# Start-up sign pipeline for x: ScalarE casts x to bf16 ahead of the PE transpose, and VectorE takes the signs while draining PSUM

A Trainium2 kernel in raw Bass, reviewed for correctness before it was run.

## The reference

~~~python
import numpy as np
import jax
import jax.numpy as jnp
def _softmax(x, axis=-1):
    return jax.nn.softmax(x, axis=axis)
def _gelu(x):
    return jax.nn.gelu(x, approximate=True)
def _silu(x):
    return jax.nn.silu(x)
def _sigmoid(x):
    return jax.nn.sigmoid(x)
def _layernorm(x, axis=-1, eps=1e-05):
    m = jnp.mean(x, axis=axis, keepdims=True)
    v = jnp.var(x, axis=axis, keepdims=True)
    return (x - m) / jnp.sqrt(v + eps)
def _scatter_add(tgt, idx, src, axis=0):
    return tgt.at[idx].add(src)
def _segment_sum(src, seg, n):
    return jax.ops.segment_sum(src, seg, n)
kernel_name = 'mk_adj_resnorm_d1_adj_r2_64b2d9'
def setup_inputs(seed: int=0):
    np.random.seed(seed)
    _w = jnp.asarray
    def _rec_inputs():
        import jax
        import jax.numpy as jnp
        _gk = jax.random.key(seed)
        x = -0.0002928 + 1 * jax.random.normal(jax.random.fold_in(_gk, 1), (8192, 256), jnp.float32)
        _a = jax.random.bernoulli(jax.random.fold_in(_gk, 2), 0.000244141, (8192, 8192))
        _a = jnp.logical_or(_a, jnp.eye(8192, dtype=bool))
        _af = _a.astype(jnp.float32)
        _af = _af * jax.random.uniform(jax.random.fold_in(_gk, 3), (8192, 8192), jnp.float32, 0.05, 1)
        adj = _af
        return (x, adj)
    x, adj = _rec_inputs()
    def _L0_gnn_setup():
        import jax, jax.numpy as jnp
        import numpy as np
        def _bin_sign(v):
            return jnp.sign(v)
        def _bin_sign_z(v):
            return jnp.maximum(jnp.sign(v), 0.0)
        key = jax.random.key(seed)
        k1, k2, k3 = jax.random.split(key, 3)
        N, D_IN, D_OUT = (4096, 256, 256)
        x = jax.random.normal(k1, (N, D_IN), dtype=jnp.float32)
        support = jax.random.uniform(k2, (N, N), dtype=jnp.float32)
        weight = jax.random.normal(k3, (D_OUT, D_IN), dtype=jnp.float32)
        return {'x': x, 'support': support, 'weight': weight}
    _L0_gnn_all = _L0_gnn_setup()
    _L0_gnn_in = {k: v for k, v in _L0_gnn_all.items() if k in ('weight',)}
    del _L0_gnn_all
    return {'x': x, 'adj': adj, 'L0_gnn_weight': _L0_gnn_in['weight']}
def reference(x, adj, L0_gnn_weight):
    import jax
    import jax.numpy as jnp
    def _L0_gnn_ref(x, support, weight):
        import jax, jax.numpy as jnp
        import numpy as np
        def _bin_sign(v):
            return jnp.sign(v)
        def _bin_sign_z(v):
            return jnp.maximum(jnp.sign(v), 0.0)
        bw = _bin_sign(weight)
        ba = _bin_sign_z(x)
        xw = ba @ bw.T
        out = support @ xw
        return jax.nn.relu(out)
    x = _layernorm(x + _L0_gnn_ref(x, adj, L0_gnn_weight), axis=-1)
    return x
_drawn_inputs = setup_inputs
def setup_inputs(seed=0):
    import zlib
    import numpy as np
    out = dict(_drawn_inputs(seed))
    spreads = {}
    factors = {}
    for name, (base, spread) in spreads.items():
        noise = np.random.default_rng([zlib.crc32(name.encode()), seed]).standard_normal(out[name].shape)
        drawn = base * np.exp(spread * noise) if base else spread * noise
        out[name] = jnp.asarray(drawn.astype(out[name].dtype))
    for name, factor in factors.items():
        out[name] = (out[name] * factor).astype(out[name].dtype)
    return out
~~~

## The kernel before

This version passed the check below.

~~~python
import concourse.bass as bass
from concourse import mybir
from contextlib import ExitStack
P = 128
Q = 32
G = P // Q
BANK = 512
def build(nc, x, adj, w, out):
    f32, f32r, bf16 = mybir.dt.float32, mybir.dt.float32r, mybir.dt.bfloat16
    ALU = mybir.AluOpType
    ACT = mybir.ActivationFunctionType
    N, D = x.shape
    MB = BANK
    NT = MB // Q
    MT = MB // P
    NBLK = N // MB
    DH = D // P
    SLOTS = 4
    CH = 8
    KC = N // CH
    KG = KC // G
    KB = KG // Q
    NCHUNK = NBLK * CH
    UK = 2
    UE = UK * MB
    UPC = KB // UK
    UB = CH * UPC
    UNITS = NBLK * UB
    RING = 6
    V_UNITS = 10
    TP = 4
    EPS = 1e-5
    GK = 4
    GROUPS = CH * KB // GK
    UPG = GK // UK
    STEP_BUFS = 2
    BACK_AT = 4
    PIECES = [(NBLK - 1, range(0, MT // 2)), (NBLK, range(MT // 2, MT))]
    kinds = ["V" if n * V_UNITS % UB < V_UNITS else "P" for n in range(UB)] * NBLK
    before = {k: [0] * (UNITS + 1) for k in "PV"}
    for n, kind in enumerate(kinds):
        for k in "PV":
            before[k][n + 1] = before[k][n] + (k == kind)
    assert "VV" not in "".join(kinds) and kinds[-1] == "P"
    def ordinal(n):
        return before[kinds[n]][n]
    X_PIECES = [(0, GK), (GK, GK)] + [(c * KB, KB) for c in range(1, CH)]
    def piece_of_group(g):
        return g if g < KB // GK else g * GK // KB + 1
    adj_v = adj.rearrange("(b t i) (c g k) -> b c g i t k", t=NT, i=Q, c=CH, g=G)
    x_turn = x.rearrange("(c g b j) d -> c g j b d", c=CH, g=G, b=KB)
    x_rows = x.rearrange("(b m p) d -> b p m d", m=MT, p=P)
    out_rows = out.rearrange("(b m p) d -> b p m d", m=MT, p=P)
    w_rows = w.rearrange("(a p) i -> p a i", p=P)
    ctx = ExitStack()
    with ctx:
        def sb(name, shape, dt):
            return ctx.enter_context(nc.sbuf_tensor(name, shape, dt))
        def sem(name):
            return ctx.enter_context(nc.semaphore(name))
        with nc.sbuf_tensor("x_sb", [P, CH * KB, D], f32) as x_sb:
            pass
        xw = sb("xw", [P, CH * KB, D], f32r)
        raw = sb("raw", [P, SLOTS, NT * KG], f32)
        turned = sb("turned", [P, TP, UE], f32)
        hi = sb("hi", [P, RING, UE], f32r)
        lo = sb("lo", [P, RING, UE], f32r)
        rows = sb("rows", [P, MT, D], f32)
        relu = sb("relu", [P, DH, MB], f32)
        ident = sb("ident", [P, P], f32)
        ident_b = sb("ident_b", [P, P], bf16)
        stats = sb("stats", [P, MT, 6], f32)
        mv = sb("mv", [P, MT, 2], f32)
        std = sb("std", [P, MT], f32)
        rstd = sb("rstd", [P, MT], f32)
        shift = sb("shift", [P, MT], f32)
        eps = sb("eps", [P, 1], f32)
        warm = sb("warm", [P, 1], f32)
        flat = [t.rearrange("p a b -> p (a b)") for t in (relu[:], rows[:])]
        step_x = flat[0].bitcast(bf16).rearrange("p (s k d) -> p s k d", s=STEP_BUFS, k=GK)
        step_xT = flat[1].bitcast(bf16).rearrange("p (s k a n) -> p s k a n", s=2, k=GK, a=DH)
        w_sb, w_neg = (flat[1][:, i * DH * D:(i + 1) * DH * D].rearrange("p (a i) -> p a i", a=DH) for i in range(2))
        sign_w = sb("sign_w", [P, DH, D], bf16)
        sign_wT = sb("sign_wT", [P, DH, D], bf16)
        ps = ctx.enter_context(nc.psum_tensor("ps", [P, 8 * BANK], f32))
        acc = [[ps[:, (2 * h + a) * BANK:(2 * h + a + 1) * BANK] for a in range(DH)] for h in range(2)]
        back = ps[:, 6 * BANK:8 * BANK].rearrange("p (m d) -> p m d", m=MT)
        turned_v = ps[:, 4 * BANK:6 * BANK]
        ps_xw = ps[:, 2 * BANK:4 * BANK].rearrange("p (k d) -> p k d", k=GK)
        ps_xT = [ps[:, b * BANK:(b + 1) * BANK].bitcast(bf16).rearrange("p (k a n) -> p k a n", k=GK, a=DH)
                 for b in (6, 7)]
        ps_wT = ps[:, 4 * BANK:5 * BANK].bitcast(bf16)[:, 0:DH * D].rearrange("p (a d) -> p a d", a=DH)
        w_loaded = sem("w_loaded")
        x_loaded = [sem(f"x_loaded{i}") for i in range(len(X_PIECES))]
        halves_loaded = [sem(f"halves_loaded{i}") for i in range(2)]
        adj_loaded = [sem(f"adj_loaded{s}") for s in range(SLOTS)]
        rows_loaded = sem("rows_loaded")
        rows_stored = sem("rows_stored")
        zeroed = sem("zeroed")
        eps_set = sem("eps_set")
        idents_made = sem("idents_made")
        w_negs = sem("w_negs")
        signs_made = sem("signs_made")
        signs_turned = sem("signs_turned")
        signs_copied = sem("signs_copied")
        steps_made = sem("steps_made")
        steps_turned = sem("steps_turned")
        steps_copied = sem("steps_copied")
        xw_made = sem("xw_made")
        xw_copied = sem("xw_copied")
        units_turned = sem("units_turned")
        his_made = sem("his_made")
        p_los_made = sem("p_los_made")
        v_los_made = sem("v_los_made")
        units_used = sem("units_used")
        first_halves = sem("first_halves")
        relus_made = sem("relus_made")
        relus_turned = sem("relus_turned")
        sums_made = sem("sums_made")
        stats_made = sem("stats_made")
        mvs_made = sem("mvs_made")
        stds_made = sem("stds_made")
        rstds_made = sem("rstds_made")
        shifts_made = sem("shifts_made")
        blocks_done = sem("blocks_done")
        last_piece_done = sem("last_piece_done")
        block = ctx.enter_context(nc.Block())
        LOWER, UPPER = range(0, G // 2), range(G // 2, G)
        def raw_view(ch):
            return raw[:, ch % SLOTS, :].rearrange("p (t k) -> p t k", t=NT)
        def start_chunk(eng, ch, quadrants):
            for g in quadrants:
                eng.dma_start(raw_view(ch)[g * Q:(g + 1) * Q],
                              adj_v[ch // CH, ch % CH, g]).then_inc(adj_loaded[ch % SLOTS], 16)
        def start_half(eng, i, quadrants):
            k0, k1 = i * KG // 2, (i + 1) * KG // 2
            for g in quadrants:
                eng.dma_start(raw_view(0)[g * Q:(g + 1) * Q, :, k0:k1],
                              adj_v[0, 0, g, :, :, k0:k1]).then_inc(halves_loaded[i], 16)
        def start_x(eng, i, quadrants):
            first, count = X_PIECES[i]
            c, k = first // KB, first % KB
            for g in quadrants:
                eng.dma_start(x_sb[g * Q:(g + 1) * Q, first:first + count],
                              x_turn[c, g, :, k:k + count]).then_inc(x_loaded[i], 16)
        def issue_at(ch, half):
            early = 4 + 2 * half if ch < CH else max(CH + 3 - ch, 0) + half
            return max(UPC * (ch - SLOTS + 1) + early, 0)
        def x_at(c, half):
            return max(UPC * c - 9 + 2 * half, 0)
        @block.sync
        def _(sp):
            sp.dma_start(w_sb, w_rows).then_inc(w_loaded, 16)
            for i in range(2):
                start_x(sp, i, LOWER)
                start_half(sp, i, LOWER)
            def load_chunk(ch):
                if ch >= SLOTS:
                    sp.wait_ge(units_turned, (ch - SLOTS + 1) * UPC)
                start_chunk(sp, ch, LOWER)
            def store_rows(b):
                sp.wait_ge(blocks_done, b + 1)
                sp.dma_start(out_rows[b], rows[:]).then_inc(rows_stored, 16)
            def load_rows(b):
                if b == 0:
                    sp.wait_ge(xw_made, GROUPS)
                else:
                    sp.wait_ge(rows_stored, b * 16)
                sp.dma_start(rows[:], x_rows[b]).then_inc(rows_loaded, 16)
            start_x(sp, 2, LOWER)
            load_chunk(1)
            for c in range(2, CH):
                for half in range(2):
                    sp.wait_ge(units_turned, x_at(c, half) + 1)
                    start_x(sp, c + 1, LOWER[half:half + 1])
                    sp.wait_ge(units_turned, issue_at(c, half) + 1)
                    start_chunk(sp, c, LOWER[half:half + 1])
            for b in range(1, NBLK):
                for c in range(CH):
                    load_chunk(b * CH + c)
                    if c == 2 and b >= 2:
                        store_rows(b - 2)
                    if c == 3:
                        load_rows(b - 1)
            store_rows(NBLK - 2)
            load_rows(NBLK - 1)
            for b, ms in PIECES:
                if b == NBLK - 1:
                    sp.wait_ge(blocks_done, NBLK)
                else:
                    sp.wait_ge(last_piece_done, 1)
                sp.dma_start(out_rows[NBLK - 1, :, ms[0]:ms[-1] + 1],
                             rows[:, ms[0]:ms[-1] + 1]).then_inc(rows_stored, 16)
            sp.wait_ge(rows_stored, (NBLK - 1 + len(PIECES)) * 16)
        @block.gpsimd
        def _(pool):
            pool.memset(eps[:], EPS).then_inc(eps_set, 1)
            pool.memset(ident[:], 0.0).then_inc(zeroed, 1)
            pool.memset(ident_b[:], 0.0).then_inc(zeroed, 1)
            pool.wait_ge(zeroed, 2)
            for m in (ident, ident_b):
                pool.affine_select(out=m[:], in_=m[:], compare_op=ALU.not_equal, fill=1.0, base=0,
                                   pattern=[[-1, P]], channel_multiplier=1).then_inc(idents_made, 1)
            for n in range(UNITS):
                if kinds[n] == "P":
                    pool.wait_ge(his_made, n + 1)
                    pool.tensor_tensor(lo[:, n % RING], turned[:, ordinal(n) % TP], hi[:, n % RING].bitcast(f32),
                                       ALU.subtract).then_inc(p_los_made, 1)
        @block.scalar
        def _(act):
            def copy_step(n):
                act.wait_ge(steps_turned, n + 1)
                if n >= 2:
                    act.wait_ge(xw_made, n - 1)
                act.activation(step_xT[:, n % 2], ps_xT[n % 2], ACT.Copy).then_inc(steps_copied, 1)
            def copy_xw(n):
                act.wait_ge(xw_made, n + 1)
                act.activation(xw[:, n * GK:(n + 1) * GK], ps_xw, ACT.Copy).then_inc(xw_copied, 1)
            def make_hi(n):
                act.wait_ge(units_turned, n + 1)
                if n >= RING:
                    act.wait_ge(units_used, n - RING + 1)
                src = turned[:, ordinal(n) % TP] if kinds[n] == "P" else turned_v
                act.activation(hi[:, n % RING], src, ACT.Copy).then_inc(his_made, 1)
            def make_relu(b):
                act.wait_ge(first_halves, b + 1)
                if b:
                    act.wait_ge(relus_turned, b * MT)
                for a in range(DH):
                    if a == 1:
                        act.wait_ge(units_used, (b + 1) * UB)
                    act.activation(relu[:, a], acc[b % 2][a], ACT.Relu).then_inc(relus_made, 1)
            def make_std(n, ms):
                act.wait_ge(mvs_made, n + 1)
                act.activation(std[:, ms], mv[:, ms, 1], ACT.Sqrt, bias=eps[:]).then_inc(stds_made, 1)
            def normalise(n, m, last):
                act.wait_ge(shifts_made, n + 1)
                done = act.activation(rows[:, m], rows[:, m], ACT.Identity,
                                      bias=shift[:, m:m + 1], scale=rstd[:, m:m + 1])
                if last:
                    done.then_inc(blocks_done, 1)
            def ending(b, u):
                if u == RING - 1:
                    make_relu(b)
                if u == 18:
                    make_std(b, slice(0, MT))
                if 22 <= u < 22 + MT:
                    normalise(b, u - 22, u - 22 == MT - 1)
            act.wait_ge(eps_set, 1)
            act.activation(warm[:], eps[:], ACT.Copy)
            for i in range(2):
                start_x(act, i, UPPER)
                start_half(act, i, UPPER)
            start_x(act, 2, UPPER)
            start_chunk(act, 1, UPPER)
            for n in range(UNITS):
                make_hi(n)
                if n == 0:
                    copy_step(1)
                for c in range(2, CH):
                    for half in range(2):
                        if n == x_at(c, half):
                            start_x(act, c + 1, UPPER[half:half + 1])
                for ch in range(2, NCHUNK):
                    for half in range(2):
                        if n == issue_at(ch, half):
                            start_chunk(act, ch, UPPER[half:half + 1])
                if n < UB:
                    g = n // UPG
                    if n % UPG and g >= 1:
                        copy_xw(g)
                    if n % UPG and 1 <= g < GROUPS - 1:
                        copy_step(g + 1)
                else:
                    ending(n // UB - 1, n % UB)
            make_relu(NBLK - 1)
            for n, ms in PIECES:
                make_std(n, slice(ms[0], ms[-1] + 1))
            n, ms = PIECES[0]
            for m in ms:
                normalise(n, m, m == ms[-1])
        @block.vector
        def _(dve):
            dve.wait_ge(w_loaded, 16)
            dve.tensor_scalar(w_neg, w_sb, 0.0, None, ALU.is_lt).then_inc(w_negs, 1)
            dve.wait_ge(w_negs, 1)
            dve.scalar_tensor_tensor(out=sign_w[:], in0=w_sb, scalar=0.0, in1=w_neg,
                                     op0=ALU.is_gt, op1=ALU.subtract).then_inc(signs_made, 1)
            def make_step(n):
                dve.wait_ge(x_loaded[piece_of_group(n)], G * 16)
                if n >= STEP_BUFS:
                    dve.wait_ge(steps_turned, n - STEP_BUFS + 1)
                dve.tensor_scalar(step_x[:, n % STEP_BUFS], x_sb[:, n * GK:(n + 1) * GK], 0.0, None,
                                  ALU.is_gt).then_inc(steps_made, 1)
            def turn(n):
                ch, u = n // UPC, n % UPC
                if ch == 0:
                    if u % 2 == 0:
                        dve.wait_ge(halves_loaded[u // 2], G * 16)
                elif u == 0:
                    dve.wait_ge(adj_loaded[ch % SLOTS], (ch // SLOTS + (ch % SLOTS > 0)) * G * 16)
                if kinds[n] == "P":
                    dst = turned[:, ordinal(n) % TP]
                    if ordinal(n) >= TP:
                        dve.wait_ge(p_los_made, ordinal(n) - TP + 1)
                else:
                    dst = turned_v
                    if n == 0:
                        dve.wait_ge(signs_copied, 1)
                    else:
                        dve.wait_ge(v_los_made, ordinal(n))
                src = raw[:, ch % SLOTS, :].rearrange("p (t k j) -> p k t j", t=NT, j=Q)[:, u * UK:(u + 1) * UK]
                dve.transpose(dst.rearrange("p (k t j) -> p k t j", k=UK, j=Q), src).then_inc(units_turned, 1)
            def make_lo(n):
                dve.wait_ge(his_made, n + 1)
                dve.tensor_tensor(lo[:, n % RING], turned_v[:, :],
                                  hi[:, n % RING].bitcast(f32), ALU.subtract).then_inc(v_los_made, 1)
            def add_rows(ms):
                dve.tensor_tensor(rows[:, ms], back[:, ms], rows[:, ms], ALU.add).then_inc(sums_made, 1)
            def make_stats(n, m):
                dve.wait_ge(sums_made, n + 1)
                dve.bn_stats(stats[:, m], rows[:, m]).then_inc(stats_made, 1)
            def make_mv(m):
                return dve.bn_aggr(mv[:, m], stats[:, m])
            def make_rstd(n, ms):
                dve.wait_ge(stds_made, n + 1)
                dve.reciprocal(rstd[:, ms], std[:, ms]).then_inc(rstds_made, 1)
            def make_shift(n, ms):
                dve.wait_ge(rstds_made, n + 1)
                dve.scalar_tensor_tensor(out=shift[:, ms], in0=mv[:, ms, 0], scalar=-1.0, in1=rstd[:, ms],
                                         op0=ALU.mult, op1=ALU.mult).then_inc(shifts_made, 1)
            def ending(b, u):
                whole = slice(0, MT)
                if u == 13:
                    dve.wait_ge(relus_turned, (b + 1) * MT)
                    dve.wait_ge(rows_loaded, (b + 1) * 16)
                    add_rows(whole)
                if u == 14:
                    for m in range(MT):
                        make_stats(b, m)
                if u == 15:
                    dve.wait_ge(stats_made, (b + 1) * MT)
                if u == 16:
                    for m in range(MT):
                        last = make_mv(m)
                    last.then_inc(mvs_made, 1)
                if u == 20:
                    make_rstd(b, whole)
                if u == 21:
                    make_shift(b, whole)
            make_step(0)
            dve.wait_ge(signs_turned, 1)
            dve.tensor_copy(sign_wT[:], ps_wT).then_inc(signs_copied, 1)
            dve.wait_ge(steps_turned, 1)
            dve.tensor_copy(step_xT[:, 0], ps_xT[0]).then_inc(steps_copied, 1)
            dve.wait_ge(xw_made, 1)
            dve.tensor_copy(xw[:, 0:GK], ps_xw).then_inc(xw_copied, 1)
            for n in range(UNITS):
                turn(n)
                if n == 0:
                    make_step(1)
                if n and kinds[n - 1] == "V":
                    make_lo(n - 1)
                c = n // UPC + 1
                if n % UPC == UPC - 1 and c < CH:
                    for g in range(c * KB // GK, (c + 1) * KB // GK):
                        make_step(g)
                if n >= UB:
                    ending(n // UB - 1, n % UB)
            dve.wait_ge(rows_loaded, NBLK * 16)
            for n, ms in PIECES:
                dve.wait_ge(relus_turned, (NBLK - 1) * MT + ms[-1] + 1)
                add_rows(slice(ms[0], ms[-1] + 1))
                for m in ms:
                    make_stats(n, m)
                dve.wait_ge(stats_made, (NBLK - 1) * MT + ms[-1] + 1)
                for m in ms:
                    last = make_mv(m)
                last.then_inc(mvs_made, 1)
            n, ms = PIECES[0]
            make_rstd(n, slice(ms[0], ms[-1] + 1))
            make_shift(n, slice(ms[0], ms[-1] + 1))
            n, ms = PIECES[1]
            make_rstd(n, slice(ms[0], ms[-1] + 1))
            dve.wait_ge(rstds_made, n + 1)
            for m in ms:
                last = dve.tensor_scalar(rows[:, m], rows[:, m], mv[:, m, 0:1], rstd[:, m:m + 1],
                                         ALU.subtract, ALU.mult)
            last.then_inc(last_piece_done, 1)
        @block.tensor
        def _(pe):
            pe.wait_ge(idents_made, 2)
            pe.wait_ge(signs_made, 1)
            for a in range(DH):
                for i in range(DH):
                    last = pe.transpose(ps_wT[:, i, a * P:(a + 1) * P], sign_w[:, a, i * P:(i + 1) * P], ident_b[:])
            last.then_inc(signs_turned, 1)
            def turn_step(n):
                pe.wait_ge(steps_made, n + 1)
                if n >= 2:
                    pe.wait_ge(steps_copied, n - 1)
                for k in range(GK):
                    for i in range(DH):
                        last = pe.transpose(ps_xT[n % 2][:, k, i], step_x[:, n % STEP_BUFS, k, i * P:(i + 1) * P],
                                            ident_b[:])
                last.then_inc(steps_turned, 1)
            def make_xw(n):
                pe.wait_ge(steps_copied, n + 1)
                if n >= 1:
                    pe.wait_ge(xw_copied, n)
                for k in range(GK):
                    for i in range(DH):
                        last = pe.matmul(ps_xw[:, k], step_xT[:, n % 2, k, i], sign_wT[:, i],
                                         start=(i == 0), stop=(i == DH - 1))
                last.then_inc(xw_made, 1)
            def use_unit(n):
                b, u = n // UB, n % UB
                if b == 0 and u % UPG == 0:
                    pe.wait_ge(xw_copied, u // UPG + 1)
                if u == 0 and b >= 2:
                    pe.wait_ge(relus_made, (b - 1) * DH)
                pe.wait_ge(p_los_made if kinds[n] == "P" else v_los_made, ordinal(n) + 1)
                def product(k, a, part):
                    step = u * UK + k
                    return pe.matmul(acc[b % 2][a], xw[:, step, a * P:(a + 1) * P],
                                     part[:, n % RING, k * MB:(k + 1) * MB],
                                     start=(step == 0 and part is hi), stop=(step == CH * KB - 1 and part is lo))
                if u == UB - 1:
                    for a in range(DH):
                        for k in range(UK):
                            for part in (hi, lo):
                                last = product(k, a, part)
                        if a == 0:
                            last.then_inc(first_halves, 1)
                else:
                    for k in range(UK):
                        for a in range(DH):
                            for part in (hi, lo):
                                last = product(k, a, part)
                last.then_inc(units_used, 1)
            def turn_back(b):
                if b:
                    pe.wait_ge(sums_made, b)
                for a in range(DH):
                    pe.wait_ge(relus_made, b * DH + a + 1)
                    for m in range(MT):
                        last = pe.transpose(back[:, m, a * P:(a + 1) * P], relu[:, a, m * P:(m + 1) * P],
                                            ident[:])
                        if a == DH - 1:
                            last.then_inc(relus_turned, 1)
            turn_step(0)
            pe.wait_ge(signs_copied, 1)
            make_xw(0)
            turn_step(1)
            for n in range(UNITS):
                use_unit(n)
                if n < UB and n % UPG == 0:
                    g = n // UPG
                    if g + 1 < GROUPS:
                        make_xw(g + 1)
                    if g + 2 < GROUPS:
                        turn_step(g + 2)
                if n >= UB and n % UB == BACK_AT:
                    turn_back(n // UB - 1)
            turn_back(NBLK - 1)
_INS = ['x', 'adj', 'L0_gnn_weight']
_OUTS = [((8192, 256), 'float32')]
def kernel(**inputs):
    import numpy as _np
    import concourse.bacc as _bacc
    from concourse import mybir as _mybir
    from concourse.bass_utils import run_bass_kernel_spmd as _run
    nc = _bacc.Bacc("TRN2", target_bir_lowering=False, num_devices=1)
    arrays, args = {}, []
    for name in _INS:
        a = _np.ascontiguousarray(inputs[name])
        arrays[f"in_{name}_dram"] = a
        args.append(nc.dram_tensor(f"in_{name}_dram", a.shape, _mybir.dt.from_np(a.dtype), kind="ExternalInput").ap())
    for i, (shape, dtype) in enumerate(_OUTS):
        dt = _mybir.dt.from_np(_np.dtype(dtype))
        args.append(nc.dram_tensor(f"out_{i}_dram", shape, dt, kind="ExternalOutput").ap())
    build(nc, *args)
    r = _run(nc, [arrays], core_ids=[0])
    got = tuple(r.results[0][f"out_{i}_dram"] for i in range(len(_OUTS)))
    return got[0]
~~~

## The change

The change rebalances the first block, where the signs of `x` are turned and multiplied by the weight signs. ScalarE now casts each group of `x` from fp32 to bf16 in `cast`. TensorE transposes the cast values, and VectorE compares them with zero as it drains PSUM in `make_step`. VectorE handles one group at a time at spread-out units, instead of comparing fp32 groups in bunches, and the very first cast stays on VectorE to shorten the start.

~~~diff
--- before.py
+++ after.py
@@ -76,9 +76,9 @@
         shift = sb("shift", [P, MT], f32)
         eps = sb("eps", [P, 1], f32)
         warm = sb("warm", [P, 1], f32)
         flat = [t.rearrange("p a b -> p (a b)") for t in (relu[:], rows[:])]
-        step_x = flat[0].bitcast(bf16).rearrange("p (s k d) -> p s k d", s=STEP_BUFS, k=GK)
+        cast_x = flat[0].bitcast(bf16).rearrange("p (s k d) -> p s k d", s=STEP_BUFS, k=GK)
         step_xT = flat[1].bitcast(bf16).rearrange("p (s k a n) -> p s k a n", s=2, k=GK, a=DH)
         w_sb, w_neg = (flat[1][:, i * DH * D:(i + 1) * DH * D].rearrange("p (a i) -> p a i", a=DH) for i in range(2))
         sign_w = sb("sign_w", [P, DH, D], bf16)
         sign_wT = sb("sign_wT", [P, DH, D], bf16)
@@ -102,11 +102,11 @@
         w_negs = sem("w_negs")
         signs_made = sem("signs_made")
         signs_turned = sem("signs_turned")
         signs_copied = sem("signs_copied")
+        casts_made = sem("casts_made")
+        casts_turned = sem("casts_turned")
         steps_made = sem("steps_made")
-        steps_turned = sem("steps_turned")
-        steps_copied = sem("steps_copied")
         xw_made = sem("xw_made")
         xw_copied = sem("xw_copied")
         units_turned = sem("units_turned")
         his_made = sem("his_made")
@@ -207,13 +207,14 @@
                     pool.tensor_tensor(lo[:, n % RING], turned[:, ordinal(n) % TP], hi[:, n % RING].bitcast(f32),
                                        ALU.subtract).then_inc(p_los_made, 1)
         @block.scalar
         def _(act):
-            def copy_step(n):
-                act.wait_ge(steps_turned, n + 1)
-                if n >= 2:
-                    act.wait_ge(xw_made, n - 1)
-                act.activation(step_xT[:, n % 2], ps_xT[n % 2], ACT.Copy).then_inc(steps_copied, 1)
+            def cast(n):
+                act.wait_ge(x_loaded[piece_of_group(n)], G * 16)
+                if n >= STEP_BUFS:
+                    act.wait_ge(casts_turned, n - STEP_BUFS + 1)
+                act.activation(cast_x[:, n % STEP_BUFS], x_sb[:, n * GK:(n + 1) * GK],
+                               ACT.Copy).then_inc(casts_made, 1)
             def copy_xw(n):
                 act.wait_ge(xw_made, n + 1)
                 act.activation(xw[:, n * GK:(n + 1) * GK], ps_xw, ACT.Copy).then_inc(xw_copied, 1)
             def make_hi(n):
@@ -252,12 +253,13 @@
                 start_x(act, i, UPPER)
                 start_half(act, i, UPPER)
             start_x(act, 2, UPPER)
             start_chunk(act, 1, UPPER)
+            cast(1)
             for n in range(UNITS):
                 make_hi(n)
                 if n == 0:
-                    copy_step(1)
+                    cast(2)
                 for c in range(2, CH):
                     for half in range(2):
                         if n == x_at(c, half):
                             start_x(act, c + 1, UPPER[half:half + 1])
@@ -268,10 +270,10 @@
                 if n < UB:
                     g = n // UPG
                     if n % UPG and g >= 1:
                         copy_xw(g)
-                    if n % UPG and 1 <= g < GROUPS - 1:
-                        copy_step(g + 1)
+                    if n % UPG and 3 <= g + 2 < GROUPS:
+                        cast(g + 2)
                 else:
                     ending(n // UB - 1, n % UB)
             make_relu(NBLK - 1)
             for n, ms in PIECES:
@@ -286,13 +288,12 @@
             dve.wait_ge(w_negs, 1)
             dve.scalar_tensor_tensor(out=sign_w[:], in0=w_sb, scalar=0.0, in1=w_neg,
                                      op0=ALU.is_gt, op1=ALU.subtract).then_inc(signs_made, 1)
             def make_step(n):
-                dve.wait_ge(x_loaded[piece_of_group(n)], G * 16)
-                if n >= STEP_BUFS:
-                    dve.wait_ge(steps_turned, n - STEP_BUFS + 1)
-                dve.tensor_scalar(step_x[:, n % STEP_BUFS], x_sb[:, n * GK:(n + 1) * GK], 0.0, None,
-                                  ALU.is_gt).then_inc(steps_made, 1)
+                dve.wait_ge(casts_turned, n + 1)
+                if n >= 2:
+                    dve.wait_ge(xw_made, n - 1)
+                dve.tensor_scalar(step_xT[:, n % 2], ps_xT[n % 2], 0.0, None, ALU.is_gt).then_inc(steps_made, 1)
             def turn(n):
                 ch, u = n // UPC, n % UPC
                 if ch == 0:
                     if u % 2 == 0:
@@ -347,25 +348,24 @@
                 if u == 20:
                     make_rstd(b, whole)
                 if u == 21:
                     make_shift(b, whole)
-            make_step(0)
+            dve.wait_ge(x_loaded[0], G * 16)
+            dve.tensor_copy(cast_x[:, 0], x_sb[:, 0:GK]).then_inc(casts_made, 1)
             dve.wait_ge(signs_turned, 1)
             dve.tensor_copy(sign_wT[:], ps_wT).then_inc(signs_copied, 1)
-            dve.wait_ge(steps_turned, 1)
-            dve.tensor_copy(step_xT[:, 0], ps_xT[0]).then_inc(steps_copied, 1)
+            make_step(0)
             dve.wait_ge(xw_made, 1)
             dve.tensor_copy(xw[:, 0:GK], ps_xw).then_inc(xw_copied, 1)
             for n in range(UNITS):
                 turn(n)
-                if n == 0:
-                    make_step(1)
                 if n and kinds[n - 1] == "V":
                     make_lo(n - 1)
-                c = n // UPC + 1
-                if n % UPC == UPC - 1 and c < CH:
-                    for g in range(c * KB // GK, (c + 1) * KB // GK):
-                        make_step(g)
+                g = n // UPG
+                if n < UB and n % UPG == 0 and g % 2:
+                    make_step(g)
+                if n < UB and n % UPC == UPC - 1 and g + 1 < GROUPS:
+                    make_step(g + 1)
                 if n >= UB:
                     ending(n // UB - 1, n % UB)
             dve.wait_ge(rows_loaded, NBLK * 16)
             for n, ms in PIECES:
@@ -395,18 +395,18 @@
                 for i in range(DH):
                     last = pe.transpose(ps_wT[:, i, a * P:(a + 1) * P], sign_w[:, a, i * P:(i + 1) * P], ident_b[:])
             last.then_inc(signs_turned, 1)
             def turn_step(n):
-                pe.wait_ge(steps_made, n + 1)
+                pe.wait_ge(casts_made, n + 1)
                 if n >= 2:
-                    pe.wait_ge(steps_copied, n - 1)
+                    pe.wait_ge(steps_made, n - 1)
                 for k in range(GK):
                     for i in range(DH):
-                        last = pe.transpose(ps_xT[n % 2][:, k, i], step_x[:, n % STEP_BUFS, k, i * P:(i + 1) * P],
+                        last = pe.transpose(ps_xT[n % 2][:, k, i], cast_x[:, n % STEP_BUFS, k, i * P:(i + 1) * P],
                                             ident_b[:])
-                last.then_inc(steps_turned, 1)
+                last.then_inc(casts_turned, 1)
             def make_xw(n):
-                pe.wait_ge(steps_copied, n + 1)
+                pe.wait_ge(steps_made, n + 1)
                 if n >= 1:
                     pe.wait_ge(xw_copied, n)
                 for k in range(GK):
                     for i in range(DH):
~~~

## The check

The check is the build for the chip, then a run in the instruction-level simulator with its race detector on. The run must end, and the outputs must be finite and agree with the reference within bounds. The ways it can end:

A. it passes
B. a data race: two accesses to the same memory (SBUF, PSUM or DRAM) that nothing orders, a PSUM bank conflict among them
C. a semaphore race: a wait that different increments can meet, or an increment or clear that is not ordered with a wait and can change what the wait sees
D. deadlock or hang: instructions wait on each other for ever, whether the build finds the cycle, the simulator stops, or the run times out
E. NaN or inf turns up in an output or on the way
F. wrong values: finite, but they differ from the reference by more than the check allows
G. a read of memory that was never written or still holds another tile's data, or an access out of bounds
H. the build refuses the kernel: no space, an operand or instruction that the hardware rules do not allow, or a check of the builder such as low-precision accumulation
I. the chip stops the program with an error

## The review, before the run

The constants are UPC=4, UB=32, GROUPS=16, UPG=2 and STEP_BUFS=2.

**Trip counts.**
- ScalarE runs `cast(1)` before the loop and `cast(2)` at n=0. It then runs `cast(g + 2)` at n=3,5,…,27, which gives 3 to 15. VectorE does group 0 inline, so `casts_made` ends at 16.
- VectorE runs `make_step(0)` first. It then runs steps 1,3,…,15 at n=2,6,…,30 and steps 2,4,…,14 at n=3,7,…,27. They are issued in numeric order, 16 in all.
- `casts_turned` comes only from TensorE and `steps_made` only from VectorE.

**Deadlock.**
- At n=4j+2, step 2j+1 needs `turn_step(2j+1)`, which TensorE runs at unit 4j-2. That needs `cast(2j+1)` from ScalarE at n=4j-1.
- At n=4j+3, step 2j+2 needs `turn_step(2j+2)` at TensorE unit 4j. That needs step 2j+1 (already issued), `copy_xw(2j)` and `cast(2j+2)`. For j ≥ 1, ScalarE issues those last two at n=4j+1.
- `make_lo` precedes `make_step` within an iteration, so V units do not hold TensorE up.
- The x pieces for `cast(2c)` are issued at units 4c-9 and 4c-7, before the cast at 4c-3. No cycle was found.

**Reuse of buffers.**
- `cast_x` in steady state: `cast(n)` waits for `casts_turned` >= n-1, so the transpose of group n-2 has finished. Safe.
- `ps_xT`: `pe.wait_ge(steps_made, n - 1)` orders VectorE's read before the next write to that bank. Safe.
- `step_xT`: `dve.wait_ge(xw_made, n - 1)` covers TensorE's reads. Its alias with `w_sb`/`w_neg` is closed by `signs_turned`, and its alias with `rows` by `sp.wait_ge(xw_made, GROUPS)`.
- `cast_x` against `relu`: `make_relu(0)` waits for `first_halves`, which follows the last transpose. Safe.
- `x_sb` against `xw`: `copy_xw(n)` follows cast, transpose, step and product of the same group. Safe.
- `back` in banks 6 and 7: step 15's read precedes `make_xw(15)` through `steps_made`, and `turn_back` comes later on TensorE. Safe.

**Operands and numerics.** `cast_x` holds 2·4·256 bf16, which fits the 1024 fp32 of `relu`. The bf16 cast keeps the sign of these normal draws, and the transpose moves bf16 unchanged. A bf16 PSUM read at an aligned start is legal, as the Trainium skill's page "PSUM — Partial Sum Buffer" states for VectorE. No rule is broken here.

**`casts_made`, the place that deserves the least trust.** It has two producers at the start:
- VectorE: `dve.tensor_copy(cast_x[:, 0], x_sb[:, 0:GK]).then_inc(casts_made, 1)`. This runs after `w_loaded`, the weight-sign work and `x_loaded[0]` >= 64.
- ScalarE: `cast(1)`. This runs after `x_loaded[1]` >= 64. With n=1 below STEP_BUFS, the guard on `casts_turned` is skipped.

Nothing orders these two. TensorE's `turn_step(0)` executes `pe.wait_ge(casts_made, n + 1)`, that is >= 1. Either increment meets it. If ScalarE's comes first, TensorE transposes `cast_x[:, 0]` before VectorE has written it.

The DMA issue order makes VectorE probably first. Pieces 0 and 1 are 512 KiB each, with 1 MiB of adjacency between them. Issue order is still not completion order: the skill's page "DMA: Bandwidth & Descriptors" says that DMAs are not ordered without their completion semaphores. VectorE also waits for the weights, which ScalarE does not.

The earlier version had no such hole. Its `steps_copied` was also shared, but ScalarE's `copy_step(1)` waited for `steps_turned` >= 2. TensorE raised that only after `make_xw(0)` had waited for VectorE's increment. The shared `xw_copied` is still chained that way, since `copy_xw(1)` needs `make_xw(1)`, which needs `xw_copied` >= 1. The shared `x_loaded` counts are waited on only at their full total of 64.

In the likely timing the values come out right, so the detector should report the ambiguous count itself. A data-race report on `cast_x` is the alternative.

Chances: A 8%, B 8%, C 78%, D 2%, E 0.5%, F 1%, G 1.5%, H 0.5%, I 0.5%.

Forecast: C

## The result

The version failed with a semaphore race.

~~~text
SemaphoreRace: Activation (I-1273) increments semaphore 125:casts_made from 1 to 2 and is not ordered after PE (I-5241)'s wait for it >= 1, which can be met by DVE (I-3384) (incremented it to 1) and also by this update: on hardware the wait may pass after either.
~~~

## The repair

A later version passed the same check. Against the failing version:

~~~diff
--- before.py
+++ after.py
@@ -103,6 +103,7 @@
         signs_made = sem("signs_made")
         signs_turned = sem("signs_turned")
         signs_copied = sem("signs_copied")
+        first_casts = sem("first_casts")
         casts_made = sem("casts_made")
         casts_turned = sem("casts_turned")
         steps_made = sem("steps_made")
@@ -210,8 +211,7 @@
         def _(act):
             def cast(n):
                 act.wait_ge(x_loaded[piece_of_group(n)], G * 16)
-                if n >= STEP_BUFS:
-                    act.wait_ge(casts_turned, n - STEP_BUFS + 1)
+                act.wait_ge(casts_turned, n - STEP_BUFS + 1)
                 act.activation(cast_x[:, n % STEP_BUFS], x_sb[:, n * GK:(n + 1) * GK],
                                ACT.Copy).then_inc(casts_made, 1)
             def copy_xw(n):
@@ -254,11 +254,8 @@
                 start_half(act, i, UPPER)
             start_x(act, 2, UPPER)
             start_chunk(act, 1, UPPER)
-            cast(1)
             for n in range(UNITS):
                 make_hi(n)
-                if n == 0:
-                    cast(2)
                 for c in range(2, CH):
                     for half in range(2):
                         if n == x_at(c, half):
@@ -271,7 +268,7 @@
                     g = n // UPG
                     if n % UPG and g >= 1:
                         copy_xw(g)
-                    if n % UPG and 3 <= g + 2 < GROUPS:
+                    if n % UPG and g + 2 < GROUPS:
                         cast(g + 2)
                 else:
                     ending(n // UB - 1, n % UB)
@@ -288,6 +285,9 @@
             dve.wait_ge(w_negs, 1)
             dve.scalar_tensor_tensor(out=sign_w[:], in0=w_sb, scalar=0.0, in1=w_neg,
                                      op0=ALU.is_gt, op1=ALU.subtract).then_inc(signs_made, 1)
+            def first_cast(n):
+                dve.wait_ge(x_loaded[n], G * 16)
+                dve.tensor_copy(cast_x[:, n], x_sb[:, n * GK:(n + 1) * GK]).then_inc(first_casts, 1)
             def make_step(n):
                 dve.wait_ge(casts_turned, n + 1)
                 if n >= 2:
@@ -349,8 +349,7 @@
                     make_rstd(b, whole)
                 if u == 21:
                     make_shift(b, whole)
-            dve.wait_ge(x_loaded[0], G * 16)
-            dve.tensor_copy(cast_x[:, 0], x_sb[:, 0:GK]).then_inc(casts_made, 1)
+            first_cast(0)
             dve.wait_ge(signs_turned, 1)
             dve.tensor_copy(sign_wT[:], ps_wT).then_inc(signs_copied, 1)
             make_step(0)
@@ -358,6 +357,8 @@
             dve.tensor_copy(xw[:, 0:GK], ps_xw).then_inc(xw_copied, 1)
             for n in range(UNITS):
                 turn(n)
+                if n == 0:
+                    first_cast(1)
                 if n and kinds[n - 1] == "V":
                     make_lo(n - 1)
                 g = n // UPG
@@ -396,7 +397,10 @@
                     last = pe.transpose(ps_wT[:, i, a * P:(a + 1) * P], sign_w[:, a, i * P:(i + 1) * P], ident_b[:])
             last.then_inc(signs_turned, 1)
             def turn_step(n):
-                pe.wait_ge(casts_made, n + 1)
+                if n < STEP_BUFS:
+                    pe.wait_ge(first_casts, n + 1)
+                else:
+                    pe.wait_ge(casts_made, n - STEP_BUFS + 1)
                 if n >= 2:
                     pe.wait_ge(steps_made, n - 1)
                 for k in range(GK):
~~~

## Which parts matter

Each of these was run through the same check:

- the repair without its part at lines 213 to 214 (from `if n >= STEP_BUFS:`) of the failing version: passed the check
- only the part of the repair at lines 257 to 274 (from `cast(1)`) of the failing version: produced NaN or inf ("NonfiniteError: ps has 131072 nan elements, 100%")
- the repair without its part at lines 257 to 274 (from `cast(1)`) of the failing version: failed with a data race ("RaceCondition: Single-core race (core 0) / WRITE(relu) without proper synchronization with prior op WRITE(relu) which is DVE instruction #8, but this WRITE is only synchronized with DVE instructions through #0. / Prior Instruction I-3396 : DVE TensorCopy wait:S[x_loaded1]>=64 out=[dt.bfloat16@relu_set+1024:[[2048, 128], [1, 1024]]] in=[dt.float32@x_sb_set+1024:[[16384, 128], [1, 1024]]]  update:S[first_casts]++1")
- the repair without its part at lines 352 to 353 (from `dve.wait_ge(x_loaded[0], G * 16)`) of the failing version: deadlocked ("DeadlockException: Deadlock detected! / simulate(): machine quiescent with 36 timeline(s) still parked — deadlock: /   core 0 I-1273: parked on SemWait { wait: SyncWait { sync_type: semaphore, id: 131, ant_name: Some("units_turned"), wait_mode: sem_ge_imm, wait_value: Some(1), wait_reg: None }, receive_overhead_ns: 8 }")
- the repair without its part at lines 361 to 399 (from `if n and kinds[n - 1] == "V":`) of the failing version: deadlocked ("DeadlockException: Deadlock detected! / simulate(): machine quiescent with 36 timeline(s) still parked — deadlock: /   core 0 I-1273: parked on SemWait { wait: SyncWait { sync_type: semaphore, id: 131, ant_name: Some("units_turned"), wait_mode: sem_ge_imm, wait_value: Some(1), wait_reg: None }, receive_overhead_ns: 8 }")
- only the part of the repair at lines 106 to 106 (from `casts_made = sem("casts_made")`) of the failing version: failed with a semaphore race, as before

## Why

`casts_made` has two producing engines that start independently.
- VectorE raises it once, for group 0: `dve.tensor_copy(cast_x[:, 0], x_sb[:, 0:GK]).then_inc(casts_made, 1)`.
- ScalarE raises it for every other group, first through the `cast(1)` that stands before its loop.

In `cast`, the guard `if n >= STEP_BUFS:` skips the wait on `casts_turned` for n=1. `cast(1)` therefore waits only for `x_loaded[1]`. No line places it after VectorE's cast or after anything TensorE does.

TensorE tells the groups apart by count alone: `pe.wait_ge(casts_made, n + 1)`. Only `turn_step(0)` waits for 1, so PE I-5241 is that wait. VectorE raises the semaphore only once and took it to 1, so the step from 1 to 2 is ScalarE's first increment, which is `cast(1)`. In the simulated timing VectorE came first. Had `cast(1)` come first, the same wait could have passed with `cast_x[:, 0]` unwritten.

The later casts do not share this fault. `cast(2)` waits for `casts_turned >= 1`, which TensorE raises only after that wait.

The repair separates the counts by engine. VectorE casts groups 0 and 1, raises `first_casts` for them and no longer raises `casts_made`. ScalarE starts at `cast(2)` and alone raises `casts_made`. `turn_step` selects the semaphore by `if n < STEP_BUFS:` and rebases the other wait to `n - STEP_BUFS + 1`. A value of 1 now means one particular cast, so this is a cure and does not merely silence the check.

The repaired version also shows what the detector accepts. Besides its load, `cast(3)` waits for `casts_turned >= 2`, and `copy_xw(1)` before it on ScalarE waits for `xw_made >= 2`; TensorE raises both before `turn_step(2)`, so `cast(3)` is not ordered after that step's wait for `casts_made >= 1`. That version passed: ScalarE's second increment cannot stand in for its first.

The runs of parts show that the pieces depend on each other.
- **Declaration of `first_casts` alone:** the same semaphore race, because nothing uses it.
- **Only the removal of `cast(1)` and the move of `cast(2)`:** NaN. Nothing writes `cast_x[:, 1]` before `turn_step(1)`, yet `cast(2)`, which fills slot 0, brings the count to 2 and `turn_step(1)` reads slot 1. One step writes 4·2·128·128 = 131072 elements, the number in the message.
- **All but that part:** a data race. Counted from 1, VectorE's compute instructions are the two sign operations, `first_cast(0)`, the `sign_wT` copy, `make_step(0)`, the `xw` copy, `turn(0)` and `first_cast(1)`, so #8 is `first_cast(1)`. The other write is unnamed. The surviving `cast(1)` fits, since it is ordered after no VectorE instruction.
- **Without `first_cast(0)`:** deadlock. On TensorE, `turn_step(0)`'s wait stands before its increment of `casts_turned`. On VectorE, `make_step(0)` stands before `turn(0)` and `first_cast(1)`. TensorE waits for `first_casts >= 1`, which only `first_cast(1)` could raise, while VectorE waits in `make_step(0)` for `casts_turned >= 1`. ScalarE is parked on `units_turned`.
- **Without lines 361 to 399:** deadlock. On ScalarE, `make_hi(0)` stands before `cast(2)`; on VectorE, `make_step(0)` stands before `turn(0)`. `turn_step(0)` waits for `casts_made`, ScalarE waits in `make_hi(0)` for `turn(0)`, and VectorE waits in `make_step(0)` for TensorE.

Dropping the `if` at lines 213 to 214 has nothing to do with the fault. The repair passed without that edit, since `cast` is then called only with n of 2 or more.

The evidence does not settle whether moving group 1 to VectorE was needed. Two smaller repairs look sufficient, both not run: a separate semaphore for group 0 alone, or a wait for `casts_turned >= 1` in `cast(1)`.

## On a chip

It could do harm: if the load of group 1 and `cast(1)` finish before VectorE's cast of group 0, TensorE can transpose stale bytes of `cast_x[:, 0]`, and the first four steps of `xw` can come out wrong with no error. This rests on the code; no run above shows it on a chip, and the order seen in the simulator was the harmless one.

## The review in hindsight

The review forecast C and named the semaphore, both increments and the wait that the tool then reported. The deciding step was to list the producers of `casts_made` and to ask what orders their first increments: "With n=1 below STEP_BUFS, the guard on `casts_turned` is skipped."

Comparison with the other shared semaphores supported this. The review showed that the earlier `steps_copied` also had two producers, but that ScalarE's first increment there came after TensorE had consumed VectorE's. It closed `xw_copied` by the same kind of chain. That separated a shared count that is chained from one that is not.

Its timing estimate, "The DMA issue order makes VectorE probably first", agrees with the message, in which DVE took the count to 1. From that it rightly expected the ambiguous count to be reported, and not wrong values. The result shows no real flaw.

## What to carry to other kernels

When a change moves work to another engine, list for each semaphore every engine that increments it, and check that a wait for a count cannot be met by the other engine's increment. Look first at start-up trips, where a guard such as `if n >= STEP_BUFS` drops the wait that orders later trips. For in-order compute instructions such as these, a semaphore per producing engine lets each count name one event; DMAs issued by one engine may finish out of order, so this does not carry over to them. The producers, the consumer's choice of semaphore and the rebased counts must change together: this repair with parts missing gave NaN, a data race or a deadlock.
